# A change to a kernel

A Trainium2 kernel in raw Bass. Each change is traced through the code before it is run; then its result is given, and at the end why.

## The inputs

From the reference program:

~~~python
kernel_name = 'mk_audio_tower_d2_tok_audfeat1024_r4_413e8f'
~~~

The reference program's inputs, by name, type and shape:

~~~text
x: float32 [8, 128, 256]
L0_tok_W: float32 [256, 128]
L0_tok_b: float32 [256]
L0_attn_Wq: float32 [256, 256]
L0_attn_Wk: float32 [256, 256]
L0_attn_Wv: float32 [256, 256]
L0_attn_Wo: float32 [256, 256]
L0_attn_bo: float32 [256]
L0_ffn_gate_w: float32 [8, 256]
L0_ffn_gate_b: float32 [8]
L0_ffn_w1: float32 [8, 256, 1024]
L0_ffn_b1: float32 [8, 1024]
L0_ffn_w2: float32 [8, 1024, 256]
L0_ffn_b2: float32 [8, 256]
L1_attn_ln_gamma: float32 [256]
L1_attn_ln_beta: float32 [256]
L1_attn_Wq: float32 [256, 256]
L1_attn_bq: float32 [256]
L1_attn_Wk: float32 [256, 256]
L1_attn_bk: float32 [256]
L1_attn_Wv: float32 [256, 256]
L1_attn_bv: float32 [256]
L1_attn_Wo: float32 [256, 256]
L1_attn_bo: float32 [256]
L1_attn_mu: float32 [1, 1, 1, 1]
L1_ffn_weight: float32 [256, 256]
L1_ffn_bias: float32 [256]
~~~

## The kernel

This version passes the check below. Parts that the changes do not touch are left out, as marked.

~~~python
from contextlib import ExitStack
import concourse.bass as bass
from concourse import mybir
F32 = mybir.dt.float32
BF16 = mybir.dt.bfloat16
I32 = mybir.dt.int32
U32 = mybir.dt.uint32
U8 = mybir.dt.uint8
ALU = mybir.AluOpType
ACT = mybir.ActivationFunctionType
AX = mybir.AxisListType.X
P = 128
B, C_IN, T = 8, 128, 256
D, HEADS = 256, 16
DH = D // HEADS
QT = T // P
TILES = B * QT
TOKENS = TILES * P
DC = D // P
EXPERTS, HID = 8, 1024
HC = HID // P
TOPK = 2
PAIRS = HEADS // 2
MOE_TILES = (TOKENS * TOPK + EXPERTS * (P - 1)) // P
SLOTS = MOE_TILES * P
LN_EPS = 1e-5
# ... lines 27 to 37 left out
ROWS = SLOTS6 * DH
SHIFT_ROW = ROWS
# ... lines 40 to 42 left out
def wait(eng, sem, count):
    if not (isinstance(count, int) and count <= 0):
        eng.wait_ge(sem, count)
def stages(batch, first, last):
    return not isinstance(batch, int) or first <= batch <= last
# ... lines 48 to 52 left out
def one(index):
    return bass.ds(index, 1)
def tower_kernel(nc, a, out):
    with ExitStack() as ctx:
# ... lines 57 to 67 left out
        w1T = sb("w1T", [P, 4, DC, D], F32)
# ... lines 69 to 72 left out
        bv1 = sb("bv1", [P, D], F32)
        bo1 = sb("bo1", [P, D], F32)
        ffn_b = sb("ffn_b", [P, D], F32)
        cols = sb("cols", [P, 4, DC], F32)
        neg_mu = sb("neg_mu", [P, 1], F32)
        ones_row = sb("ones_row", [1, P], F32)
        onesb = sb("onesb", [P, P], BF16)
        before = sb("before", [P, P], BF16)
# ... lines 81 to 86 left out
        gates = sb("gates", [P, TILES, TOPK], F32)
        pos = sb("pos", [P, TOPK, TILES], I32)
        ypos = sb("ypos", [P, TOPK, QT], I32)
# ... lines 90 to 140 left out
        wraw = carve([9, DC, D], F32, 4)
# ... lines 142 to 157 left out
        stackq = carve([2, HEADS, T], BF16, 2)
        stackk = carve([2, HEADS, T], BF16, 2)
        vaug = carve([2, QT, HEADS, 32], F32, 4)
# ... lines 161 to 163 left out
        mT = carve([T], BF16, 2)
# ... lines 165 to 177 left out
        first = carve([2, PAIRS, 2, 512], F32, 4)
        second = carve([4, 2, 512], F32, 4)
        stackq1 = carve([2, HEADS, T], BF16, 2)
        stackk1 = carve([2, HEADS, T], BF16, 2)
        n_y = w0T[:, 0:TOPK]
# ... lines 183 to 186 left out
        n_xT = carve([DC, T], F32, 4)
        n_qkp = [carve([3, DC, T], BF16, 2) for _ in range(2)]
        n_qkr = [carve([DC, T], F32, 4) for _ in range(2)]
        n_vaug = carve([2, QT, HEADS, 32], F32, 4)
# ... lines 191 to 193 left out
        n_oT = carve([DC, T], F32, 4)
        n_gate = carve([QT, TOPK], F32, 4)
# ... lines 196 to 200 left out
        amax = carve([2, QT], F32, 4)
# ... lines 202 to 217 left out
        psum = ctx.enter_context(nc.psum_tensor("psum", [P, 8, 512], F32))
# ... lines 219 to 221 left out
        misc = [psum[:, 6, :], psum[:, 7, :]]
        turned = psum[:, 4:6, :]
        xg = nc.dram_tensor("xg", (EXPERTS * CAP, D), F32, kind="Internal").ap()
        yg = nc.dram_tensor("yg", (SLOTS, D), F32, kind="Internal").ap()
# ... lines 226 to 243 left out
        y_in = [sem(f"y_in{u}") for u in range(2)]
        S = {n: sem(n) for n in names}
        x_in = [sem(f"x_in{u}") for u in range(2)]
        LAST = B - 1
        def upto(eng, name, b, each=1):
            wait(eng, S[name], each * ((min(b, LAST) if isinstance(b, int) else b) + 1))
        def parity_count(k, u, d):
            return k + (u + d) // 2 + 1
# ... lines 252 to 256 left out
        def settled(eng):
            eng.sem_inc(S["settle"], 1)
        def batches(eng, iteration):
            for b in range(-2, 2):
                iteration(b, b % 2, b // 2)
            with eng.Fori(0, (B - 4) // 2) as it:
                for u in range(2):
                    iteration(it * 2 + (2 + u), u, it + 1)
            for b in range(B - 2, B + 2):
                iteration(b, b % 2, b // 2)
# ... lines 267 to 270 left out
        def load_tile(sp, i):
            r = sp.value_load(tile_row[0:1, i:i + 1], min_val=0, max_val=EXPERTS * CAP - P)
            sp.dma_start(xt_in[:, i % 2], xg[bass.ds(r, P), :]).then_inc(x_ld[i % 2], 16)
        def zero_tails(eng, experts):
            eng.wait_ge(S["set_done"], 1)
            eng.wait_ge(S["p_step"], 1)
            for e in experts:
# ... lines 278 to 284 stand in the diff
            @block.sync
            def _(sp):
                def load_x(b, u, k):
                    wait(sp, S["scans_done"], 2 * (b - 1))
                    sp.dma_start(xin[:, u, :], a["x"][one(b), :, :].rearrange("o c t -> c (o t)")).then_inc(x_in[u], 16)
                def spread_row(dst, name, landed):
                    sp.dma_start(dst[:], row(a[name]).to_broadcast(list(dst.shape))).then_inc(landed, 16)
                load_x(0, 0, 0)
# ... lines 293 to 298 stand in the diff
                    sp.dma_start(wraw[:, 4 + i], a[name].rearrange("(j p) i -> p j i", p=P)).then_inc(S["w_in"], 16)
                sp.dma_start(graw[0:EXPERTS, :], a["L0_ffn_gate_w"]).then_inc(S["w_in"], 16)
# ... lines 301 to 306 stand in the diff
                            sp.dma_start(cols[:, i, :], a[name].rearrange("(j p) -> p j", p=P)).then_inc(S["w_in"], 16)
                            continue
                        for j in range(DC):
                            sp.dma_start(cols[:, i, j:j + 1], a[name][j * P:(j + 1) * P].rearrange("(h d o) -> d h o", h=HALVES, o=1)
                                         ).then_inc(S["w_in"], 16)
# ... lines 312 to 316 left out
                def spread(b, u, part, which, done, landed):
                    sp.wait_ge(done, b + 1)
                    if part == 0 and which == 0:
                        settled(sp)
                        wait(sp, S["st_mm"], PAIRS * (b - 1))
                    stack = (stackq, stackk)[which]
                    for slot in (Q_SLOTS, K_SLOTS)[which][part]:
                        sp.dma_start(stack[DH * slot:DH * (slot + 1), u].rearrange("d h t -> d (h t)"),
                                     qkp[which][:, part].rearrange("p j t -> p (j t)")).then_inc(landed, 16)
# ... lines 326 to 342 stand in the diff
                        load_w2(5)
                    if isinstance(b, int) and b == 1:
                        sp.wait_ge(S["wT_mm"], WT_STEPS)
# ... lines 346 to 351 stand in the diff
                zero_tails(sp, range(0, EXPERTS, 2))
                sp.wait_ge(S["p_step"], TILE_E_STEP)
                load_w1(sp, 0)
                sp.wait_ge(S["zfill"], 16 * EXPERTS)
                for u in range(2):
                    sp.wait_ge(scat[u], 16 + 16 * TOPK * QT * B // 2)
# ... lines 358 to 360 left out
            def _(pool):
# ... lines 362 to 378 left out
                pool.affine_select(out=before[:], in_=before[:], compare_op=ALU.is_ge, fill=1.0, base=0,
                                   pattern=[[-1, P]], channel_multiplier=1).then_inc(S["consts"], 1)
                pool.affine_select(out=identb[:], in_=identb[:], compare_op=ALU.not_equal, fill=1.0, base=0,
                                   pattern=[[-1, P]], channel_multiplier=1).then_inc(S["consts"], 1)
                pool.affine_select(out=causal[:], in_=causal[:], compare_op=ALU.is_ge, fill=NEG, base=0,
                                   pattern=[[-1, P]], channel_multiplier=1).then_inc(S["consts"], 1)
                pool.memset(zeros[:], 0.0).then_inc(S["set_done"], 1)
                pool.dma_start(gate_b[:], row(a["L0_ffn_gate_b"]).to_broadcast([P, EXPERTS])).then_inc(scat[0], 16)
                pool.dma_start(neg_mu[:], a["L1_attn_mu"].rearrange("a b c d -> (a b) (c d)").to_broadcast([P, 1])
                               ).then_inc(scat[1], 16)
                def norm_scale(b, n, got, s_eps, s_rstd):
                    pool.wait_ge(got, QT * (b + 1))
                    settled(pool)
                    pool.tensor_scalar(veps[:, n, :], mv[:, n, :, 1], LN_EPS, None, ALU.add).then_inc(s_eps, 1)
                    pool.wait_ge(s_eps, b + 1)
                    pool.tensor_tensor(rstd[:, n, :], veps[:, n, :], half_exp[:], ALU.pow).then_inc(s_rstd, 1)
                def iteration(b, u, k):
                    if stages(b - 1, 0, LAST):
                        if isinstance(b, int) and b == 1:
# ... lines 398 to 406 left out
                    if stages(b - 2, 0, LAST):
                        pool.wait_ge(S["xslot_done"], b)
                        settled(pool)
                        for c in range(TOPK):
                            for q in range(QT):
                                pool.indirect_dma_start(
                                    out=xg, out_offset=bass.IndirectOffsetOnAxis(ap=xslot[:, c, q:q + 1], axis=0),
                                    in_=x2h[:, u, q, :], in_offset=None).then_inc(scat[u], 16)
                batches(pool, iteration)
                for u in range(2):
                    pool.wait_ge(scat[u], 16 + 16 * TOPK * QT * B // 2)
                pool.dma_start(w2s[:, EXPERTS - 1], a["L0_ffn_w2"][EXPERTS - 1].rearrange("(c p) n -> p c n", p=P)
# ... lines 419 to 426 stand in the diff
                    if n % 4 < 2:
                        src = src.rearrange("p k (h d) -> p k d h", h=HALVES)
                        w = w.rearrange("p k (d h) -> p k d h", h=HALVES)
                    act.wait_ge(S["wT_mm"], n + 2)
                    act.activation(w, src, ACT.Copy, scale=DH ** -0.5 if n % 4 == 0 else 1.0).then_inc(S["wT_done"], 1)
# ... lines 432 to 445 left out
                def iteration(b, u, k):
# ... lines 447 to 492 left out
                batches(act, iteration)
                zero_tails(act, range(1, EXPERTS, 2))
            @block.vector
# ... lines 496 to 502 stand in the diff
                                      ALU.subtract).then_inc(rest, 1)
                def split_last(b, which, second, last):
                    dve.wait_ge(second, b + 1)
                    dve.tensor_tensor(qkp[which][:, 2], qkr[which], qkp[which][:, 1], ALU.subtract).then_inc(last, 1)
                def statistics(b, n, s_stat, s_mv):
                    settled(dve)
                    for q in range(QT):
                        dve.bn_stats(bst[:, n, q, :], h[:, one(b * QT + q), :].rearrange("p o d -> p (o d)")).then_inc(s_stat, 1)
                    dve.wait_ge(s_stat, QT * (b + 1))
                    settled(dve)
                    for q in range(QT):
                        dve.bn_aggr(mv[:, n, q, :], bst[:, n, q, :]).then_inc(s_mv, 1)
# ... lines 515 to 525 left out
                def gate_logits(g):
# ... lines 527 to 531 left out
                    ins = dve.tensor_tensor(g_l[:], misc[1][:, 0:QT * EXPERTS].rearrange("p (q e) -> p q e", q=QT),
# ... lines 533 to 536 left out
                def choose_experts(g):
# ... lines 538 to 543 left out
                    for q in range(QT):
                        ins = dve.max(top[:, q, :], g_p[:, q, :])
                    link(g, ins)
                    settled(dve)
                    for q in range(QT):
                        ins = dve.max_index(topi[:, q, :], top[:, q, :], g_p[:, q, :])
# ... lines 550 to 556 left out
                def rank_tokens(g, u, before_it):
# ... lines 558 to 562 left out
                    for c in range(TOPK):
                        link(g, dve.tensor_tensor(sel[:, c], hot2[:, c], rk[:], ALU.mult))
                    link(g, dve.tensor_reduce(rk2[:], sel[:], AX, ALU.add))
                    dve.tensor_copy(rank[:, :, bass.ds(g * QT, QT)], rk2[:])
                    dve.wait_ge(scat[1 - u], before_it)
                    dve.scalar_tensor_tensor(out=xslot[:], in0=topf[:], scalar=float(CAP), in1=rk2[:], op0=ALU.mult,
# ... lines 569 to 577 stand in the diff
                            dve.wait_ge(S["sn_mm"], PAIRS * b + p + 1)
                            dve.tensor_reduce(mx[:, 2 * p:2 * p + 2, :],
                                              area3[p % 3][:, :, 0:3 * P].rearrange("p i (n k) -> p i n k", k=P),
                                              AX, ALU.max).then_inc(S["mx_done"], 1)
                        dve.wait_ge(S["mx_done"], PAIRS * (b + 1))
                        dve.tensor_scalar(mxn, mx, -1.0, None, ALU.mult).then_inc(S["mxn_done"], 1)
# ... lines 584 to 680 left out
            def _(pe):
# ... lines 682 to 709 left out
                def project_rows(bank, w, done):
                    for j in range(DC):
                        for c in range(DC):
                            mm = pe.matmul(bank[:, j * T:(j + 1) * T], w0T[:, w, c, j * P:(j + 1) * P], xT[:, c, :],
                                           start=(c == 0), stop=(c == DC - 1))
                    mm.then_inc(done, 1)
                def project_tokens(bank, x, w, done):
                    for q in range(QT):
                        for c in range(DC):
                            mm = pe.matmul(bank[:, q * D:(q + 1) * D], x[:, c, q * P:(q + 1) * P], w(c),
                                           start=(c == 0), stop=(c == DC - 1))
                    mm.then_inc(done, 1)
# ... lines 722 to 756 left out
                def weigh_values(b, u, g):
                    pe.wait_ge(S["exp_done"], PAIRS * b + 2 * g + 2)
                    if g == 0:
                        upto(pe, "v_done", b + 1)
                        wait(pe, S["on_done"], QT * b)
                    if g == 2:
                        wait(pe, S["oT_done"], b)
                    for kt in range(QT):
                        for i in range(4):
                            pr = probs[:, 2 * g + i // 2, i % 2]
                            dst = pv_out[32 * i:32 * i + 32, g]
                            mm = pe.matmul(dst if kt == 0 else dst[:, P:T], vaug[:, u, kt, head_of(4 * g + i), :],
                                           pr[:, 0:T] if kt == 0 else pr[:, T:T + P], start=(kt == 0), stop=(kt == 1))
                    mm.then_inc(S["pv_mm"], 1)
                def iteration(b, u, k):
# ... lines 772 to 775 left out
                    if isinstance(b, int) and b == 0:
                        late_turns()
                    if stages(b + 1, 0, LAST):
                        pe.wait_ge(S["xh_done"], QT * (b + 2))
                        wait(pe, S["h1_done"], b - 1)
                        turn(misc[1], lambda q, c: xh[:, q, c * P:(c + 1) * P], S["xT_mm"])
# ... lines 782 to 788 stand in the diff
                        pe.wait_ge(S["xn_done"], QT * (b - 1))
                        wait(pe, S["xslot_done"], b - 1)
                        upto(pe, "h0_done", b + 1)
                        turn(misc[0], lambda q, c: x2h[:, u, q, c * P:(c + 1) * P], S["xt2_mm"])
# ... lines 793 to 879 left out
        with nc.Block() as block:
            @block.sync
            def _(sp):
                def iteration(i, u):
                    if i == 2:
                        sp.dma_start(w8, a["L1_ffn_weight"].rearrange("(j p) i -> p j i", p=P)).then_inc(S["w8_in"], 16)
                    v = 1 - u
                    if has(i + 3) and i + 3 >= 1:
                        wait(sp, S["tx_mm"], i + 2)
                        load_tile(sp, i + 3)
                        wait(sp, S["l1_hi"], i + 4 - W1_BUFS)
                        load_w1(sp, i + 3)
                    if has(i):
                        sp.wait_ge(S["y_ev"], i + 1)
                        sp.dma_start(yg[i * P:(i + 1) * P, :], yt[:, u]).then_inc(y_st[u], 16)
# ... lines 895 to 897 left out
            HALF = HC // 2
            @block.scalar
            def _(act):
                def iteration(i, u):
                    v = 1 - u
                    if has(i + 1):
# ... lines 904 to 906 left out
                        for c in range(HALF):
                            ins = act.activation(hidT[:, v, c, :], psum[:, 2 * v, c * P:(c + 1) * P], ACT.Relu,
                                                 bias=b1c[:, v, c:c + 1])
# ... lines 910 to 919 left out
            def _(dve):
# ... lines 921 to 950 left out
                def iteration(i, u):
                    v = 1 - u
                    if has(i + 1):
# ... lines 954 to 959 left out
                        for c in range(HALF, HC):
                            ins = dve.tensor_scalar(hidT[:, v, c, :], psum[:, 2 * v + 1, (c - HALF) * P:(c - HALF + 1) * P],
# ... lines 962 to 977 left out
            def _(pe):
# ... lines 979 to 991 left out
                def iteration(i, u):
# ... lines 993 to 1000 left out
                    if has(i):
# ... lines 1002 to 1023 left out
                        wait(pe, S["y_ev"], i - 1)
                        for c in range(HC):
                            mm = pe.matmul(psum[:, 4 + u, 0:D], hidT[:, u, c, :],
# ... lines 1027 to 1041 stand in the diff
                def spread(b, u, part, which, done, landed):
                    sp.wait_ge(done, b + 1)
                    if part == 0 and which == 0:
                        settled(sp)
                        wait(sp, S["s2_mm"], PAIRS * (b - 1))
                    stack = (stackq1, stackk1)[which]
                    for slot in (Q_SLOTS, K_SLOTS)[which][part]:
                        sp.dma_start(stack[DH * slot:DH * (slot + 1), u].rearrange("d h t -> d (h t)"),
                                     n_qkp[which][:, part].rearrange("p j t -> p (j t)")).then_inc(landed, 16)
                def iteration(b, u, k):
                    if stages(b + 1, 0, LAST):
                        spread(b + 1, 1 - u, 0, 0, S["n_qh"], S["n_stkq"])
                        spread(b + 1, 1 - u, 0, 1, S["n_kh"], S["n_stkk"])
                        spread(b + 1, 1 - u, 1, 0, S["n_qm"], S["n_stkq"])
# ... lines 1056 to 1062 stand in the diff
                    pool.wait_ge(got, QT * (b + 1))
                    settled(pool)
                    scale, shift = (1.0 + LN1_EPS, LN_EPS * LN1_EPS) if n == 0 else (1.0, LN_EPS)
# ... lines 1066 to 1097 stand in the diff
                def function(out, in_, f):
                    if f == ACT.Exp:
                        return act.activation(out, in_, ACT.Exp)
                    return act.activation(out, in_, ACT.Sigmoid, bias=neg_mu[:])
                def iteration(b, u, k):
                    v = 1 - u
                    def pass1(p):
                        if stages(b, 0, LAST):
                            act.wait_ge(S["s1_mm"], PAIRS * b + p + 1)
                            function(first[:, u, p], area[p % 2], FIRST[u]).then_inc(S["f1_done"], 1)
                    def high(which, got, landed, done):
                        act.wait_ge(got, b + 2)
                        wait(act, landed, 16 * SLOTS6 * (b + 1))
                        for j in range(DC):
                            ins = act.activation(n_qkp[which][:, 0, j], misc[which][:, j * T:(j + 1) * T], ACT.Identity,
                                                 bias=cols[:, 2 + which, j:j + 1])
                        ins.then_inc(done, 1)
# ... lines 1115 to 1146 stand in the diff
                    pass1(7)
                    if stages(b, 0, LAST):
                        for p in range(PAIRS):
# ... lines 1150 to 1160 stand in the diff
                        dve.bn_stats(n_bst[:, n, q, :], h[:, one(b * QT + q), :].rearrange("p o d -> p (o d)")).then_inc(s_stat, 1)
                    dve.wait_ge(s_stat, QT * (b + 1))
                    settled(dve)
                    for q in range(QT):
                        dve.bn_aggr(n_mom[:, n, q, :], n_bst[:, n, q, :]).then_inc(s_mv, 1)
                def split_rest(b, which, got, rest):
                    dve.wait_ge(got, b + 1)
                    for j in range(DC):
                        ins = dve.scalar_tensor_tensor(out=n_qkr[which][:, j], in0=misc[which][:, j * T:(j + 1) * T],
                                                       scalar=cols[:, 2 + which, j:j + 1], in1=n_qkp[which][:, 0, j],
                                                       op0=ALU.add, op1=ALU.subtract)
                    ins.then_inc(rest, 1)
                def split_last(b, which, second_part, last):
                    dve.wait_ge(second_part, b + 1)
                    dve.tensor_tensor(n_qkp[which][:, 2], n_qkr[which], n_qkp[which][:, 1], ALU.subtract).then_inc(last, 1)
# ... lines 1176 to 1188 stand in the diff
                        o1 = turned.rearrange("p q (h c) -> p q h c", c=32)
                        for q in range(QT):
                            dve.reciprocal(n_rr[:, q, :], o1[:, q, :, DH]).then_inc(S["n_rr"], 1)
                        for q in range(QT):
                            dve.wait_ge(S["n_rr"], QT * (b - 1) + q + 1)
                            wait(dve, S["n_ot2"], b - 1)
                            dve.tensor_tensor(n_onat[:, q].rearrange("p (j h d) -> p h j d", j=DC, d=DH),
                                              o1[:, q, :, 0:DH].rearrange("p (h j) d -> p h j d", j=DC),
                                              n_rr[:, q, :].rearrange("p (h j o) -> p h j o", j=DC, o=1).to_broadcast([P, HALVES, DC, DH]),
                                              ALU.mult).then_inc(S["n_on"], 1)
                    if stages(b + 1, 0, LAST):
                        wait(dve, S["n_qm"], b + 1)
# ... lines 1201 to 1241 stand in the diff
                        for q in range(QT):
                            dve.tensor_scalar(x3[:, one((b - 1) * QT + q), :], h[:, one((b - 1) * QT + q), :],
                                              n_mom[:, 1, q, 0:1], n_rs[:, 1, q:q + 1], ALU.subtract,
                                              ALU.mult).then_inc(S["x3_done"], 1)
                        dve.wait_ge(S["x3_done"], QT * b)
                        wait(dve, S["am_done"], 2 * (b - 1))
                        settled(dve)
                        dve.tensor_reduce(amax[:, 0], x3[:, bass.ds((b - 1) * QT, QT), :], AX, ALU.max,
# ... lines 1250 to 1256 stand in the diff
                def turn(bank, src, done):
                    for c in range(DC):
                        for q in range(QT):
                            mm = pe.transpose(bank[:, c * T + q * P:c * T + (q + 1) * P], src(q, c), ident[:])
                    mm.then_inc(done, 1)
                def project_rows(bank, w, done):
                    for j in range(DC):
                        for c in range(DC):
# ... lines 1265 to 1276 stand in the diff
                        for kt in range(QT):
                            mm = pe.matmul(area[p % 2][:, i, kt * T:(kt + 1) * T],
                                           stackk1[0:ROWS, u, hd, kt * P:(kt + 1) * P], stackq1[0:ROWS, u, hd, :],
                                           start=True, stop=True)
                    mm.then_inc(done, 1)
                def weigh_values(b, u, g):
                    products_made(pe, b, 2 * g)
                    products_made(pe, b, 2 * g + 1)
                    if g == 0:
                        pe.wait_ge(S["n_v_done"], b + 1)
                        wait(pe, S["n_on"], QT * b)
                    for kt in range(QT):
                        for i in range(4):
                            mm = pe.matmul(pv_out[32 * i:32 * i + 32, g], n_vaug[:, u, kt, head_of(4 * g + i), :],
                                           first[:, u, 2 * g + i // 2, i % 2, kt * T:(kt + 1) * T],
                                           start=(kt == 0), stop=(kt == QT - 1))
                    mm.then_inc(S["n_pv"], 1)
                def iteration(b, u, k):
                    v = 1 - u
                    def pass1(p):
                        if stages(b, 0, LAST):
                            if p == 0:
                                pe.wait_ge(S["n_stkq"], 16 * SLOTS6 * (b + 1))
                                pe.wait_ge(S["n_stkk"], 16 * SLOTS6 * (b + 1))
                            if p < 2:
                                wait(pe, S["f2_done"], PAIRS * b - 1 + p)
# ... lines 1303 to 1346 stand in the diff
                                pe.wait_ge(S["f1_done"], PAIRS * b + 7 + p)
# ... lines 1348 to 1356 stand in the diff
                for b in range(B):
                    sp.wait_ge(S["f_out"], b + 1)
                    sp.dma_start(out[b].rearrange("(q p) d -> p q d", p=P), f_out[:, b % 2]).then_inc(o_out[b % 2], 16)
                for u in range(2):
                    sp.wait_ge(o_out[u], 16 * B // 2)
            @block.scalar
            def _(act):
# ... lines 1364 to 1369 left out
                def rounded(b):
# ... lines 1371 to 1373 left out
                    act.activation(f_o[:, b % 2].rearrange("p q d -> p (q d)"), psum[:, 4 + b % 2, :], ACT.Copy,
                                   scale=scale_o).then_inc(S["f_o"], 1)
# ... lines 1376 to 1481 left out
~~~

## The check

Each version is built for the chip and then run in the instruction-level simulator with its race detector on. The run must end, and the outputs must be finite and agree with the reference within bounds. A version can fail by a data race, a semaphore race, a deadlock, NaN or inf, wrong values, a read of memory that it has not written, or a refusal by the build. The simulator fills memory that was never written with NaN and refuses most reads of bytes that still belong to an earlier tile.

## Change 1, to the kernel above

~~~diff
--- before.py
+++ after.py
@@ -278,7 +278,7 @@
                 n = eng.value_load(cnt[0:1, e:e + 1], min_val=0, max_val=TOKENS)
                 eng.dma_start(xg[bass.ds(n + e * CAP, P), :], zeros[:]).then_inc(S["zfill"], 16)
         TILE_E_STEP = 14
-        LATE_LOADS = 16 * 16
+        LATE_LOADS = 17 * 16
         WT_STEPS = 10
         PLAN_STEPS = 19
         with nc.Block() as block:
@@ -293,6 +293,8 @@
                 sp.dma_start(wraw[:, 8, :, 0:C_IN],
                              a["L0_tok_W"].rearrange("(j p) i -> p j i", p=P)).then_inc(S["w_tok"], 16)
                 spread_row(tok_b, "L0_tok_b", S["w_tok"])
+                for i, name in enumerate(["L0_attn_Wq", "L0_attn_Wk", "L0_attn_Wv", "L0_attn_Wo"]):
+                    sp.dma_start(wraw[:, i], a[name].rearrange("(j p) i -> p j i", p=P)).then_inc(S["w_heads"], 16)
                 load_x(1, 1, 0)
                 spread_row(bo0, "L0_attn_bo", S["w_in"])
                 for i, name in enumerate(["L1_attn_Wq", "L1_attn_Wk", "L1_attn_Wv", "L1_attn_Wo"]):
@@ -301,6 +303,9 @@
                 sp.dma_start(b1raw[0:EXPERTS, :], a["L0_ffn_b1"]).then_inc(S["w_in"], 16)
                 for dst, name in ((bv1, "L1_attn_bv"), (bo1, "L1_attn_bo"), (ffn_b, "L1_ffn_bias")):
                     spread_row(dst, name, S["w_in"])
+                sp.wait_ge(S["consts"], 15)
+                sp.dma_start(stackk[SHIFT_ROW:SHIFT_ROW + 1].rearrange("o u h t -> o (u h t)").rearrange("o (a b) -> o a b", b=P),
+                             onesb[0:2 * HEADS * QT, :]).then_inc(S["w_in"], 16)
                 with nc.allow_non_contiguous_dma(reason="256 scalars each, one per partition"):
                     for i, name in enumerate(["L1_attn_ln_gamma", "L1_attn_ln_beta", "L1_attn_bq", "L1_attn_bk"]):
                         if i < 2:
@@ -326,17 +331,6 @@
                 def iteration(b, u, k):
                     if stages(b + 2, 2, LAST):
                         load_x(b + 2, u, k + 1)
-                    if stages(b, 0, LAST):
-                        sp.wait_ge(S["mT_done"], b + 1)
-                        sp.dma_start(stackq[SHIFT_ROW:SHIFT_ROW + 1, u], mT[0:HEADS, :]).then_inc(S["mrow"], 16)
-                    if stages(b + 1, 0, LAST):
-                        v = 1 - u
-                        spread(b + 1, v, 0, 0, S["qh_done"], S["stk_q"])
-                        spread(b + 1, v, 0, 1, S["kh_done"], S["stk_k"])
-                        spread(b + 1, v, 1, 0, S["qm_done"], S["stk_q"])
-                        spread(b + 1, v, 1, 1, S["km_done"], S["stk_k"])
-                        spread(b + 1, v, 2, 0, S["ql_done"], S["stk_q"])
-                        spread(b + 1, v, 2, 1, S["kl_done"], S["stk_k"])
                     if isinstance(b, int) and b == 0:
                         load_w2(0)
                         load_w2(4)
@@ -346,6 +340,17 @@
                         for e in range(1, 4):
                             load_w2(e)
                         load_b2()
+                    if stages(b, 0, LAST):
+                        sp.wait_ge(S["mT_done"], b + 1)
+                        sp.dma_start(stackq[SHIFT_ROW:SHIFT_ROW + 1, u], mT[0:HEADS, :]).then_inc(S["mrow"], 16)
+                    if stages(b + 1, 0, LAST):
+                        v = 1 - u
+                        spread(b + 1, v, 0, 0, S["qh_done"], S["stk_q"])
+                        spread(b + 1, v, 0, 1, S["kh_done"], S["stk_k"])
+                        spread(b + 1, v, 1, 0, S["qm_done"], S["stk_q"])
+                        spread(b + 1, v, 1, 1, S["km_done"], S["stk_k"])
+                        spread(b + 1, v, 2, 0, S["ql_done"], S["stk_q"])
+                        spread(b + 1, v, 2, 1, S["kl_done"], S["stk_k"])
                 batches(sp, iteration)
                 sp.wait_ge(S["xT_mm"], B)
                 load_w2(6)
@@ -419,8 +424,6 @@
                                ).then_inc(S["w_late"], 16)
             @block.scalar
             def _(act):
-                for i, name in enumerate(["L0_attn_Wq", "L0_attn_Wk", "L0_attn_Wv", "L0_attn_Wo"]):
-                    act.dma_start(wraw[:, i], a[name].rearrange("(j p) i -> p j i", p=P)).then_inc(S["w_heads"], 16)
                 def weight_copy(n):
                     src = psum[:, n % 4, :].rearrange("p (k o) -> p k o", o=P)
                     w = (w0T, w1T)[n // 4][:, n % 4].rearrange("p c (j o) -> p (c j) o", o=P)
@@ -496,7 +499,8 @@
             def _(dve):
                 dve.memset(decay, 1.0 - ALPHA).then_inc(S["ones_done"], 1)
                 dve.memset(xslot[:], 0).then_inc(S["xslot_done"], 1)
-                dve.wait_ge(S["ones_done"], 1)
+                dve.memset(vaug[:, :, :, :, DH:32], 1.0).then_inc(S["ones_done"], 1)
+                dve.wait_ge(S["ones_done"], 2)
                 def split_rest(b, which, first, rest):
                     dve.wait_ge(first, b + 1)
                     dve.tensor_tensor(qkr[which], misc[which].rearrange("p (c t) -> p c t", c=DC), qkp[which][:, 0],
@@ -569,9 +573,6 @@
                                              op1=ALU.add).then_inc(S["xslot_done"], 1)
                     assert step[0] == GATE_STEPS, step[0]
                 def iteration(b, u, k):
-                    if isinstance(b, int) and b == 0:
-                        dve.memset(vaug[:, :, :, :, DH:32], 1.0).then_inc(S["ones_done"], 1)
-                        dve.memset(stackk[SHIFT_ROW:SHIFT_ROW + 1], 1.0).then_inc(S["ones_done"], 1)
                     if stages(b, 0, LAST):
                         wait(dve, S["mneg_done"], 2 * b)
                         for p in range(PAIRS):
@@ -782,7 +783,7 @@
                     if isinstance(b, int) and b == 0:
                         pe.wait_ge(S["wT_done"], WT_STEPS + 3)
                         pe.wait_ge(S["consts"], 15)
-                        pe.wait_ge(S["ones_done"], 3)
+                        pe.wait_ge(S["ones_done"], 2)
                     if stages(b, 0, LAST):
                         scores_for_max(b, u)
                     if stages(b - 2, 0, LAST):
@@ -1027,15 +1028,13 @@
                                            w2s[:, one(e), c, :].rearrange("p o n -> p (o n)"), start=(c == 0), stop=(c == HC - 1))
                         mm.then_inc(S["l2_mm"], 1)
                 moe_tiles(iteration)
-        POOL_PAIRS = (2, 5)
+        def all_batches(iteration):
+            for b in range(-2, B + 2):
+                iteration(b, b % 2, b // 2)
         def products_made(eng, b, p):
             if p < 0:
                 b, p = b - 1, p + PAIRS
-            if p in POOL_PAIRS:
-                wait(eng, S["prodP"], len(POOL_PAIRS) * b + POOL_PAIRS.index(p) + 1)
-            else:
-                mine = [x for x in range(PAIRS) if x not in POOL_PAIRS]
-                wait(eng, S["prodD"], len(mine) * b + mine.index(p) + 1)
+            wait(eng, S["prodD"], PAIRS * b + p + 1)
         with nc.Block() as block:
             @block.sync
             def _(sp):
@@ -1056,7 +1055,7 @@
                         spread(b + 1, 1 - u, 1, 1, S["n_km"], S["n_stkk"])
                         spread(b + 1, 1 - u, 2, 0, S["n_ql"], S["n_stkq"])
                         spread(b + 1, 1 - u, 2, 1, S["n_kl"], S["n_stkk"])
-                batches(sp, iteration)
+                all_batches(iteration)
             @block.gpsimd
             def _(pool):
                 def norm_scale(b, n, got, s_eps, s_rstd):
@@ -1066,32 +1065,29 @@
                     pool.tensor_scalar(n_veps[:, n, :], n_mom[:, n, :, 1], scale, shift, ALU.mult, ALU.add).then_inc(s_eps, 1)
                     pool.wait_ge(s_eps, b + 1)
                     pool.tensor_tensor(n_rs[:, n, :], n_veps[:, n, :], half_exp[:], ALU.pow).then_inc(s_rstd, 1)
-                def multiply(b, u, p):
-                    pool.wait_ge(S["f2_done"], PAIRS * b + p + 1)
-                    pool.tensor_tensor(first[:, u, p], first[:, u, p], second[:, p % 4], ALU.mult).then_inc(S["prodP"], 1)
+                def gather(b, u):
+                    pool.wait_ge(S["ypos_done"], 2 * (b + 1))
+                    wait(pool, S["comb_done"], 4 * b)
+                    settled(pool)
+                    for c in range(TOPK):
+                        for q in range(QT):
+                            pool.indirect_dma_start(
+                                out=n_y[:, c, q, :], out_offset=None, in_=yg,
+                                in_offset=bass.IndirectOffsetOnAxis(ap=ypos[:, c, q:q + 1], axis=0)).then_inc(y_in[u], 16)
                 def iteration(b, u, k):
-                    if stages(b + 2, 0, LAST):
-                        pool.wait_ge(S["ypos_done"], 2 * (b + 3))
-                        wait(pool, S["comb_done"], 4 * (b + 2))
-                        settled(pool)
-                        for c in range(TOPK):
-                            for q in range(QT):
-                                pool.indirect_dma_start(
-                                    out=n_y[:, c, q, :], out_offset=None, in_=yg,
-                                    in_offset=bass.IndirectOffsetOnAxis(ap=ypos[:, c, q:q + 1], axis=0)).then_inc(y_in[u], 16)
                     if stages(b - 1, 0, LAST):
                         pool.wait_ge(S["n_xh"], QT * b)
                         v = h[:, bass.ds((b - 1) * QT, QT), :]
                         pool.tensor_tensor(v, v, bo1[:].rearrange("p (o d) -> p o d", o=1).to_broadcast([P, QT, D]),
                                            ALU.add).then_inc(S["n_hbo"], 1)
+                    if stages(b + 3, 1, LAST):
+                        gather(b + 3, 1 - u)
                     if stages(b + 2, 0, LAST):
                         norm_scale(b + 2, 0, S["n_mv"], S["n_eps"], S["n_rstd"])
                     if stages(b - 1, 0, LAST):
                         norm_scale(b - 1, 1, S["m_mv"], S["m_eps"], S["m_rstd"])
-                    if stages(b, 0, LAST):
-                        for p in POOL_PAIRS:
-                            multiply(b, u, p)
-                batches(pool, iteration)
+                gather(0, 0)
+                all_batches(iteration)
             @block.scalar
             def _(act):
                 FIRST = (ACT.Exp, ACT.Sigmoid)
@@ -1115,32 +1111,34 @@
                     def second_part(which, got, done):
                         act.wait_ge(got, b + 2)
                         act.copy(n_qkp[which][:, 1], n_qkr[which]).then_inc(done, 1)
+                    def turned_x(c):
+                        if stages(b + 1, 0, LAST):
+                            act.wait_ge(S["n_xT_mm"], b + 2)
+                            wait(act, S["n_v_mm"], b + 1)
+                            act.activation(n_xT[:, c], misc[1][:, c * T:(c + 1) * T], ACT.Identity,
+                                           scale=cols[:, 0, c:c + 1], bias=cols[:, 1, c:c + 1]).then_inc(S["n_xT_done"], 1)
+                    turned_x(0)
                     pass1(0)
+                    turned_x(1)
                     pass1(1)
-                    pass1(2)
                     if stages(b - 1, 0, LAST):
                         act.wait_ge(S["n_pv"], 4 * b)
                         wait(act, S["n_ot1"], b - 1)
                         act.copy(n_oa, pv_out).then_inc(S["n_oa"], 1)
-                    if stages(b + 1, 0, LAST):
-                        act.wait_ge(S["n_xT_mm"], b + 2)
-                        wait(act, S["n_v_mm"], b + 1)
-                        for c in range(DC):
-                            ins = act.activation(n_xT[:, c], misc[1][:, c * T:(c + 1) * T], ACT.Identity,
-                                                 scale=cols[:, 0, c:c + 1], bias=cols[:, 1, c:c + 1])
-                        ins.then_inc(S["n_xT_done"], 1)
+                    pass1(2)
                     pass1(3)
                     if stages(b + 1, 0, LAST):
                         high(0, S["n_q_mm"], S["n_stkq"], S["n_qh"])
                     pass1(4)
                     if stages(b + 1, 0, LAST):
                         high(1, S["n_k_mm"], S["n_stkk"], S["n_kh"])
-                        second_part(0, S["n_qr"], S["n_qm"])
-                    pass1(5)
                     if stages(b - 1, 0, LAST):
                         act.wait_ge(S["n_ot2"], b)
                         wait(act, S["n_wo"], b - 1)
                         act.copy(n_oT.rearrange("p c t -> p (c t)"), misc[0]).then_inc(S["n_oT"], 1)
+                    if stages(b + 1, 0, LAST):
+                        second_part(0, S["n_qr"], S["n_qm"])
+                    pass1(5)
                     if stages(b + 1, 0, LAST):
                         second_part(1, S["n_kr"], S["n_km"])
                     pass1(6)
@@ -1150,11 +1148,9 @@
                             act.wait_ge(S["s2_mm"], PAIRS * b + p + 1)
                             products_made(act, b, p - 4)
                             function(second[:, p % 4], area[p % 2], FIRST[v]).then_inc(S["f2_done"], 1)
-                batches(act, iteration)
+                all_batches(iteration)
             @block.vector
             def _(dve):
-                dve.memset(n_vaug[:, :, :, :, DH:32], 1.0).then_inc(S["set_done"], 1)
-                dve.memset(amax[:, 1], 0.0).then_inc(S["set_done"], 1)
                 def statistics(b, n, s_stat, s_mv):
                     settled(dve)
                     for q in range(QT):
@@ -1176,13 +1172,24 @@
                 def multiply(b, u, p):
                     dve.wait_ge(S["f2_done"], PAIRS * b + p + 1)
                     dve.tensor_tensor(first[:, u, p], first[:, u, p], second[:, p % 4], ALU.mult).then_inc(S["prodD"], 1)
+                def places(b):
+                    dve.tensor_copy(ypos[:], pos[:, :, bass.ds(b * QT, QT)]).then_inc(S["ypos_done"], 1)
+                    dve.tensor_copy(n_gate, gates[:, bass.ds(b * QT, QT), :]).then_inc(S["ypos_done"], 1)
                 def iteration(b, u, k):
                     v = 1 - u
                     if stages(b + 2, 0, LAST):
-                        wait(dve, y_in[v], 64 * (parity_count(k, u, 1)))
-                        dve.tensor_copy(ypos[:], pos[:, :, bass.ds((b + 2) * QT, QT)]).then_inc(S["ypos_done"], 1)
-                        wait(dve, S["comb_done"], 4 * (b + 2))
-                        dve.tensor_copy(n_gate, gates[:, bass.ds((b + 2) * QT, QT), :]).then_inc(S["ypos_done"], 1)
+                        dve.wait_ge(y_in[u], 64 * (parity_count(k, u, 2)))
+                        dve.wait_ge(S["ypos_done"], 2 * (b + 3))
+                        for c in range(TOPK):
+                            for q in range(QT):
+                                hv = h[:, one((b + 2) * QT + q), :].rearrange("p o d -> p (o d)")
+                                if c == 1:
+                                    dve.wait_ge(S["comb_done"], 4 * (b + 2) + q + 1)
+                                dve.scalar_tensor_tensor(out=hv, in0=n_y[:, c, q, :], scalar=n_gate[:, q, c:c + 1], in1=hv,
+                                                         op0=ALU.mult, op1=ALU.add).then_inc(S["comb_done"], 1)
+                        dve.wait_ge(S["comb_done"], 4 * (b + 3))
+                    if stages(b + 3, 1, LAST):
+                        places(b + 3)
                     if stages(b - 1, 0, LAST):
                         dve.wait_ge(S["n_ot1"], b)
                         wait(dve, S["n_on"], QT * (b - 1))
@@ -1201,41 +1208,34 @@
                         split_rest(b + 1, 0, S["n_qh"], S["n_qr"])
                         split_rest(b + 1, 1, S["n_kh"], S["n_kr"])
                     if stages(b + 2, 0, LAST):
-                        dve.wait_ge(y_in[u], 64 * (parity_count(k, u, 2)))
-                        dve.wait_ge(S["ypos_done"], 2 * (b + 3))
-                        for c in range(TOPK):
-                            for q in range(QT):
-                                hv = h[:, one((b + 2) * QT + q), :].rearrange("p o d -> p (o d)")
-                                if c == 1:
-                                    dve.wait_ge(S["comb_done"], 4 * (b + 2) + q + 1)
-                                dve.scalar_tensor_tensor(out=hv, in0=n_y[:, c, q, :], scalar=n_gate[:, q, c:c + 1], in1=hv,
-                                                         op0=ALU.mult, op1=ALU.add).then_inc(S["comb_done"], 1)
-                        dve.wait_ge(S["comb_done"], 4 * (b + 3))
                         wait(dve, S["n_xh"], QT * (b + 2))
                         statistics(b + 2, 0, S["n_stat"], S["n_mv"])
                     if stages(b + 1, 0, LAST):
                         split_last(b + 1, 0, S["n_qm"], S["n_ql"])
-                        dve.wait_ge(S["n_v_mm"], b + 2)
-                        dve.tensor_tensor(n_vaug[:, v, :, :, 0:DH], misc[1].rearrange("p (q h d) -> p q h d", q=QT, h=HEADS),
-                                          bv1[:].rearrange("p (o h d) -> p o h d", o=1, h=HEADS).to_broadcast([P, QT, HEADS, DH]),
-                                          ALU.add).then_inc(S["n_v_done"], 1)
-                        split_last(b + 1, 1, S["n_km"], S["n_kl"])
                     if stages(b - 1, 0, LAST):
                         dve.wait_ge(S["n_wo"], b)
                         dve.wait_ge(S["n_hbo"], b)
                         hv = h[:, bass.ds((b - 1) * QT, QT), :]
                         dve.tensor_tensor(hv, misc[0].rearrange("p (q d) -> p q d", q=QT), hv, ALU.add).then_inc(S["n_h3"], 1)
-                        dve.wait_ge(S["n_h3"], b)
-                        wait(dve, S["x3_done"], QT * (b - 1))
-                        statistics(b - 1, 1, S["m_stat"], S["m_mv"])
                     if stages(b + 2, 0, LAST):
                         wait(dve, S["n_xT_mm"], b + 2)
                         dve.wait_ge(S["n_rstd"], b + 3)
                         for q in range(QT):
                             dve.tensor_scalar(n_xh[:, q:q + 1, :], h[:, one((b + 2) * QT + q), :], n_mom[:, 0, q, 0:1],
                                               n_rs[:, 0, q:q + 1], ALU.subtract, ALU.mult).then_inc(S["n_xh"], 1)
+                    if stages(b + 1, 0, LAST):
+                        split_last(b + 1, 1, S["n_km"], S["n_kl"])
+                    if stages(b - 1, 0, LAST):
+                        dve.wait_ge(S["n_h3"], b)
+                        wait(dve, S["x3_done"], QT * (b - 1))
+                        statistics(b - 1, 1, S["m_stat"], S["m_mv"])
+                    if stages(b + 1, 0, LAST):
+                        dve.wait_ge(S["n_v_mm"], b + 2)
+                        dve.tensor_tensor(n_vaug[:, v, :, :, 0:DH], misc[1].rearrange("p (q h d) -> p q h d", q=QT, h=HEADS),
+                                          bv1[:].rearrange("p (o h d) -> p o h d", o=1, h=HEADS).to_broadcast([P, QT, HEADS, DH]),
+                                          ALU.add).then_inc(S["n_v_done"], 1)
                     for p in range(PAIRS):
-                        if p not in POOL_PAIRS and stages(b, 0, LAST):
+                        if stages(b, 0, LAST):
                             multiply(b, u, p)
                     if stages(b - 1, 0, LAST):
                         dve.wait_ge(S["m_rstd"], b)
@@ -1250,7 +1250,10 @@
                                           apply_absolute_value=True).then_inc(S["am_done"], 1)
                         dve.wait_ge(S["am_done"], 2 * b - 1)
                         dve.tensor_tensor(amax[:, 1], amax[:, 1], amax[:, 0], ALU.max).then_inc(S["am_done"], 1)
-                batches(dve, iteration)
+                places(0)
+                dve.memset(n_vaug[:, :, :, :, DH:32], 1.0).then_inc(S["set_done"], 1)
+                dve.memset(amax[:, 1], 0.0).then_inc(S["set_done"], 1)
+                all_batches(iteration)
             @block.tensor
             def _(pe):
                 pe.wait_ge(S["set_done"], 3)
@@ -1265,12 +1268,11 @@
                             mm = pe.matmul(bank[:, j * T:(j + 1) * T], w1T[:, w, c, j * P:(j + 1) * P], n_xT[:, c, :],
                                            start=(c == 0), stop=(c == DC - 1))
                     mm.then_inc(done, 1)
-                def project_tokens(bank, x, w, done):
-                    for q in range(QT):
-                        for c in range(DC):
-                            mm = pe.matmul(bank[:, q * D:(q + 1) * D], x[:, c, q * P:(q + 1) * P], w1T[:, w, c, :],
-                                           start=(c == 0), stop=(c == DC - 1))
-                    mm.then_inc(done, 1)
+                def project_token_tile(bank, x, w, q):
+                    for c in range(DC):
+                        mm = pe.matmul(bank[:, q * D:(q + 1) * D], x[:, c, q * P:(q + 1) * P], w1T[:, w, c, :],
+                                       start=(c == 0), stop=(c == DC - 1))
+                    return mm
                 def scores(b, u, p, done):
                     for i in range(2):
                         hd = 2 * p + i
@@ -1303,44 +1305,47 @@
                             else:
                                 pe.wait_ge(S["f1_done"], PAIRS * b + p - 1)
                             scores(b, u, p, S["s1_mm"])
-                    pass1(0)
-                    pass1(1)
-                    if stages(b - 1, 0, LAST):
-                        weigh_values(b - 1, v, 2)
-                    pass1(2)
-                    if stages(b - 1, 0, LAST):
-                        weigh_values(b - 1, v, 3)
                     if stages(b + 1, 0, LAST):
                         pe.wait_ge(S["n_xh"], QT * (b + 2))
                         wait(pe, S["n_v_done"], b + 1)
                         turn(misc[1], lambda q, c: n_xh[:, q, c * P:(c + 1) * P], S["n_xT_mm"])
+                    pass1(0)
+                    if stages(b - 1, 0, LAST):
+                        weigh_values(b - 1, v, 2)
+                    pass1(1)
+                    pass1(2)
+                    if stages(b - 1, 0, LAST):
+                        weigh_values(b - 1, v, 3)
                     pass1(3)
+                    if stages(b + 1, 0, LAST):
+                        pe.wait_ge(S["n_xT_done"], DC * (b + 2))
+                        wait(pe, S["n_h3"], b - 1)
+                        project_rows(misc[0], 0, S["n_q_mm"])
                     if stages(b - 1, 0, LAST):
                         pe.wait_ge(S["n_oa"], b)
                         for q in range(QT):
                             for g in range(4):
                                 mm = pe.transpose(turned[:, q, g * P:(g + 1) * P], n_oa[:, g, q * P:(q + 1) * P], ident[:])
                         mm.then_inc(S["n_ot1"], 1)
-                    if stages(b + 1, 0, LAST):
-                        pe.wait_ge(S["n_xT_done"], b + 2)
-                        wait(pe, S["n_h3"], b - 1)
-                        project_rows(misc[0], 0, S["n_q_mm"])
                     pass1(4)
                     if stages(b + 1, 0, LAST):
                         project_rows(misc[1], 1, S["n_k_mm"])
-                    pass1(5)
                     if stages(b - 1, 0, LAST):
                         pe.wait_ge(S["n_on"], QT * b)
                         upto(pe, "n_qr", b + 1)
                         turn(misc[0], lambda q, c: n_onat[:, q, c * P:(c + 1) * P], S["n_ot2"])
+                    pass1(5)
+                    if stages(b - 1, 0, LAST):
+                        pe.wait_ge(S["n_oT"], b)
+                        project_token_tile(misc[0], n_oT, 3, 0)
                     pass1(6)
+                    if stages(b - 1, 0, LAST):
+                        project_token_tile(misc[0], n_oT, 3, 1).then_inc(S["n_wo"], 1)
+                    pass1(7)
                     if stages(b + 1, 0, LAST):
                         pe.wait_ge(S["n_kr"], b + 2)
-                        project_tokens(misc[1], n_xT, 2, S["n_v_mm"])
-                    pass1(7)
-                    if stages(b - 1, 0, LAST):
-                        pe.wait_ge(S["n_oT"], b)
-                        project_tokens(misc[0], n_oT, 3, S["n_wo"])
+                        project_token_tile(misc[1], n_xT, 2, 0)
+                        project_token_tile(misc[1], n_xT, 2, 1).then_inc(S["n_v_mm"], 1)
                     if stages(b, 0, LAST):
                         for p in range(PAIRS):
                             if p < 2:
@@ -1348,9 +1353,10 @@
                             else:
                                 pe.wait_ge(S["f2_done"], PAIRS * b + p - 1)
                             scores(b, u, p, S["s2_mm"])
-                            if p in (5, 7):
-                                weigh_values(b, u, (p - 5) // 2)
-                batches(pe, iteration)
+                            if p == 6:
+                                weigh_values(b, u, 0)
+                        weigh_values(b, u, 1)
+                all_batches(iteration)
         with nc.Block() as block:
             @block.sync
             def _(sp):
~~~

### Trace

1. The hunks, in order.
 - `LATE_LOADS` goes from 256 to 272.
 - SP now issues the four L0 weight loads into `wraw[:, 0..3]` (`w_heads`). ACT loses them.
 - SP waits for `consts` 15, then copies `onesb[0:64, :]` into row `SHIFT_ROW` of `stackk` and increments `w_in`.
 - In SP's first-block iteration, the `load_w2`/`load_b2` groups move ahead of the `mT` copy and the spreads.
 - DVE sets the ones columns of `vaug` at the start. The `stackk` memset goes, and PE waits for `ones_done` 2 instead of 3.
 - `POOL_PAIRS` and `prodP` go, so DVE does all products under `prodD`. The attention block uses `all_batches`.
 - Pool gathers one batch earlier, and DVE gains `places`.
 - `n_xT_done` counts per `c`. `project_tokens` is split per tile. The orders on PE, ACT and DVE change.

2. Does 17 match the increments of `w_in`? `bo0` 1, L1 weights 4, `graw` 1, `b1raw` 1, three rows 3, cols 2 + 2·2 = 6. The sum is 16, and the new copy makes 17, so 17·16 = 272. The old constant 16 confirms that the hidden lines add none.

3. Shape of the new copy. The destination row holds 2·16·256 = 8192 bf16, viewed as [1, 64, 128]. The source is 64·128 = 8192 bf16. The `mT` copy pairs [1, 16, 256] with [16, 256] in the same way. Destination partitions come from dim 0 only, with one partition, as the SBUF page of the Trainium skill requires. The source is guarded by `consts` 15, the count PE also needs.

4. Can PE read the ones row before it lands? PE's `iteration` at b = 0 calls `late_turns()` before `scores_for_max`, and `late_turns` turns weights that arrive under `w_in`. Its wait line is left out; the constant `LATE_LOADS` exists for such a wait, and only the full 272 means that all 17 copies have landed. Could SP hang on `consts` 15? The printed increments are Pool selects ahead of anything from SP. The other increments are left out.

5. `ones_done`: the decay memset makes 1, the `vaug` memset 2, and PE waits for 2. ACT's copies write `vaug` columns 0:DH and the memset writes DH:32, so they are disjoint. Whether `vaug` overlays a startup buffer depends on hidden `carve` lines. The value part of `vaug` for batch 0 is written in iteration −1, before `late_turns`, so it cannot overlay the L1 raws.

6. Moved `load_w2(0), (4), (5)`: at b = 0 they lose the wait `mT_done` ≥ 1, which implied that `late_turns` was over. Do those slices lie over `wraw`? The `w2s` address is left out. Slices 1..3 carry their own `wT_mm` ≥ 10, which still stands before them, while 0, 4 and 5 never had one. No printed line shows an overlap. SP at b = 1 waiting for `wT_mm` 10 needs only PE's b = 0, so no cycle forms.

7. `all_batches`: b = −2 gives u = 0, k = −1. In the old loop, b = 2·it + 2 + u had k = it + 1 = b//2. The values match for all twelve trips.

8. Gather chain. `places(0)` makes `ypos_done` 2, and `gather(0, 0)` wants 2 and raises `y_in[0]` to 64. DVE at b = −2 waits 64·(−1 + 1 + 1) = 64, combines, waits for `comb_done` 4, then `places(1)` makes 4. `gather(1, 1)` wants `ypos_done` 4 and `comb_done` 4. At b = −1, `y_in[1]` ≥ 64·(−1 + 3//2 + 1) = 64. At b = 4, `places(7)` and `gather(7, 1)`; at b = 5, `stages(8, 1, 7)` is false and DVE consumes batch 7 with k = 2, u = 1: 64·(2 + 1 + 1) = 256, four gathers of odd batches. `ypos` is overwritten only after the gather reading it has completed, and `n_gate` and `n_y` only after `comb_done`. Closed.

9. Deadlock walk, middle trip b = 3.
 - PE turns batch 4 (`n_xh` 10, `n_v_done` 4, both from DVE trip 2). ACT makes `n_xT_done` 9, does pass1(0), then 10 and pass1(1), then waits for `n_pv` 12.
 - PE does pass1(0), values 2, pass1(1), then pass1(2), which needs `f1_done` 25 (pair 0, done), then values 3, giving `n_pv` 12. ACT's pass1(2) is not needed for that.
 - PE pass1(3) needs 26, present. The Q projection needs `n_xT_done` 10, present. The transpose needs `n_oa` 3, then DVE makes `n_on` 6.
 - ACT high(0) and high(1) feed DVE's rests. PE `n_ot2` needs `n_on` 6 and `n_qr` 5, both ready. ACT `n_oT` follows. PE pass1(5) needs `f1_done` 28 (pair 3), present, and tile 0 of Wo needs `n_oT` 3.
 - pass1(7) needs 30 (pair 5), which ACT reaches after `second_part(0)`. V needs `n_kr` 5. ACT's `second_part(1)` feeds DVE's K remainder, and DVE then waits for `n_v_mm` 5, which PE reaches.
 No wait points backwards.

10. Second pass: ACT pair 4 needs `prodD` 25, and DVE multiplies pair 0 after `f2_done` 25. PE values 0 after p = 6 needs `prodD` 26, and values 1 needs 28. Pairs p − 4 with p < 4 compute to ≤ 0 at b = 0 and are skipped. All of these can be met.

11. PSUM. Is bank 6 shared unsafely while Wo is split? Bank 6 was read by ACT's `n_oT` copy, and `n_oT` ≥ b precedes tile 0. Tile 1 opens with `start` in the same bank. The PSUM page of the Trainium skill says that this clears bits, not data, and tile 0 is complete. DVE reads after `n_wo`, and the next Q projection waits for `n_h3`. Bank 7: the K projection follows `n_xT_done` for both halves, V follows `n_kr`, and the next turn follows `n_v_done`. Values 0 waits for `n_on` before rewriting the transposed result.

12. SBUF reuse: `n_xT` waits for the previous `n_v_mm`. `n_vaug` of parity v was last read by values 3 of batch b − 1, ahead of the V projection on PE. `first[u]` of batch b − 2 was read by PE before the scores that ACT waits for. `n_mom[0]` is guarded by `n_xh` and the rstd chain, and `n_mom[1]` by `x3_done`. Pool's bias add at b touches batch b − 1 after `n_xh`, while the combine touches b + 2.

13. Start: `places(0)` waits for nothing, so `set_done` still reaches 3 for PE. Pool's norm for b + 2 comes after the gather, which needs only the combine of b + 2, so `n_rstd` arrives.

14. Weighing: no printed place fails. The riskiest access is the early load of `w2s` slices 0, 4 and 5, whose overlay is not printed. Next is the ones row, closed by the raised `LATE_LOADS` through `late_turns`. The attention block closes on its counts, so a pass is forecast.

Verdict before the run: it passes the check (chance of passing: 75 in 100).

### Result

The version passed the check. It also gave the right result on a Trainium2 chip.

## Why change 1 passed

A near version failed with a semaphore race:

~~~text
SemaphoreRace: Pool (I-386) increments semaphore 118:ones_done from 2 to 3 and is not ordered after DVE (I-1076)'s wait for it >= 2, which can be met by DVE (I-1072) (incremented it to 1), DVE (I-1074) (incremented it to 2) and also by DVE (I-1072) (incremented it to 1) and this update: on hardware the wait may pass after either.
~~~

From that version to this one:

~~~diff
--- before.py
+++ after.py
@@ -279,5 +279,5 @@
                 eng.dma_start(xg[bass.ds(n + e * CAP, P), :], zeros[:]).then_inc(S["zfill"], 16)
         TILE_E_STEP = 14
-        LATE_LOADS = 16 * 16
+        LATE_LOADS = 17 * 16
         WT_STEPS = 10
         PLAN_STEPS = 19
@@ -304,4 +304,7 @@
                 for dst, name in ((bv1, "L1_attn_bv"), (bo1, "L1_attn_bo"), (ffn_b, "L1_ffn_bias")):
                     spread_row(dst, name, S["w_in"])
+                sp.wait_ge(S["consts"], 15)
+                sp.dma_start(stackk[SHIFT_ROW:SHIFT_ROW + 1].rearrange("o u h t -> o (u h t)").rearrange("o (a b) -> o a b", b=P),
+                             onesb[0:2 * HEADS * QT, :]).then_inc(S["w_in"], 16)
                 with nc.allow_non_contiguous_dma(reason="256 scalars each, one per partition"):
                     for i, name in enumerate(["L1_attn_ln_gamma", "L1_attn_ln_beta", "L1_attn_bq", "L1_attn_bk"]):
@@ -389,7 +392,4 @@
                 pool.dma_start(neg_mu[:], a["L1_attn_mu"].rearrange("a b c d -> (a b) (c d)").to_broadcast([P, 1])
                                ).then_inc(scat[1], 16)
-                pool.wait_ge(S["consts"], 15)
-                pool.wait_ge(S["set_done"], 1)
-                pool.memset(stackk[SHIFT_ROW:SHIFT_ROW + 1], 1.0).then_inc(S["ones_done"], 1)
                 def norm_scale(b, n, got, s_eps, s_rstd):
                     pool.wait_ge(got, QT * (b + 1))
@@ -784,5 +784,5 @@
                         pe.wait_ge(S["wT_done"], WT_STEPS + 3)
                         pe.wait_ge(S["consts"], 15)
-                        pe.wait_ge(S["ones_done"], 3)
+                        pe.wait_ge(S["ones_done"], 2)
                     if stages(b, 0, LAST):
                         scores_for_max(b, u)
~~~

The easiest place to break was the ones row of `stackk`. It left DVE and needed a new writer and a new signal. Here SP copies it from `onesb` after `sp.wait_ge(S["consts"], 15)` and counts it under `w_in`, with `LATE_LOADS = 17 * 16`. `ones_done` then has only the two DVE memsets as sources, `decay` (to 1) and `vaug[:, :, :, :, DH:32]` (to 2). So `dve.wait_ge(S["ones_done"], 2)` can be met only by both.

The near version let Pool fill the row and add to `ones_done`. Its message names Pool (I-386) raising 2 to 3, not ordered after DVE (I-1076)'s wait for 2. That wait could be met by I-1072 and I-1074, or by I-1072 and Pool's update. I-1072 and I-1074 are likely the `decay` and `vaug` memsets. Pool's waits on `consts` and `set_done` did not order it after DVE's wait. The rule comes from the message: no unordered increment may stand in for one that a wait counts.

In the kernel before the change, all three increments came from DVE, and its early wait asked only for 1. `w_in` takes 16 increments of 16 from other SP copies, and only the full 272 covers all 17. The wait that uses `LATE_LOADS` is left out.

The trace in hindsight. The forecast was right. Steps 2, 4 and 5 came nearest: 17 copies make 272, and `ones_done` gets 1 then 2 from two DVE memsets. Step 5 tested only PE's wait and never DVE's own wait for 2, the one that raced in the near version.

Step 13 is false in "which needs only the combine of b + 2": `gather(b + 3, 1 - u)` also waits for `ypos_done` at 2·(b + 4), which `places(b + 3)` supplies.

Steps 4 and 14 rest on the unprinted wait in `late_turns`, step 5's overlay argument and step 6 on hidden `carve` lines and addresses, and step 11's last sentence on where `pv_out` lies. The pass settles for the simulator that the early `load_w2` calls and the new waits neither race nor hang; the chip run gave right values.

To carry over. When a fill moves to another engine or queue, check every wait on the semaphore it increments, including the other engine's own early wait, for a second set of increments that could meet it. When it moves to a counted load semaphore, raise the full count by that copy's 16.
